# Normalised decay recurrence with residual, then a routed four-expert feed-forward layer

A Trainium2 kernel in raw Bass, and a series of changes to it. Each change is traced through the code, then its result is given.

The first part runs `ITA` = 2 iterations. SP loads row tiles, Pool normalises them, PE transposes them into PSUM banks, ACT takes exponentials and logarithms, and DVE runs the scans and adds the residual into `x1t`. In `rows`, PE transposes `x1t` back through the two `PR` banks (5 and 6) and puts router logits into bank `PL`; ACT copies the rows to `x1`, and DVE takes their statistics and the logits. Radix rounds then pick 512 tokens for each of four experts. For each expert, Pool gathers rows, PE multiplies split high and low halves of weights and activations, ACT applies Gelu, DVE scales, and Pool scatters with add. Counting semaphores order the handovers between engines and between dependent instructions of one engine.

## The inputs

The reference program's inputs, by name, type and shape:

~~~text
x: float32 [8, 256, 512]
ctx_2048: float32 [8, 256, 512]
g_xattn: float32 [1]
g_ffn: float32 [1]
L0_xattn_time_decay: float32 [512]
L0_xattn_time_first: float32 [512]
L0_ffn_Wg: float32 [512, 4]
L0_ffn_bg: float32 [4]
L0_ffn_W1: float32 [4, 512, 2048]
L0_ffn_W2: float32 [4, 2048, 512]
~~~

## The kernel

This version passes the check below. Parts that the changes do not touch are left out, as marked.

~~~python
from contextlib import ExitStack
import numpy as np
import concourse.bass as bass
from concourse import mybir
P = 128
BATCH, SEQ, D = 8, 256, 512
N = BATCH * SEQ
E, H, TOPK = 4, 2048, 2
CAP = N // E
TT = N // P
CT = D // P
HT = H // P
ST = CAP // P
BPT = 4
UN = BPT * P
UPB = 2 * CT
ITA = TT // (2 * BPT)
ROUNDS = 15
FAR = 10000.0
EPS = 1e-5
U_LEAST = -62.0
ALU = mybir.AluOpType
ACT = mybir.ActivationFunctionType
AX = mybir.AxisListType
# ... lines 25 to 29 left out
RMAX = bass.bass_isa.ReduceOp.max
C_ID, C_TRI, C_SLOT, C_TOK, C_TIE, C_RESET, C_RADIX = 0, 128, 256, 768, 784, 800, 928
C_ALL = C_RADIX + 4 * ROUNDS
def constant_table():
    t = np.zeros((P, C_ALL), np.float32)
    t[:, C_ID:C_ID + P] = np.eye(P)
    t[:, C_TRI:C_TRI + P] = np.triu(np.ones((P, P)), 1)
    t[:, C_SLOT:C_SLOT + CAP] = np.arange(CAP) - FAR
    t[:, C_TOK:C_TOK + TT] = np.arange(TT)[None] * P + np.arange(P)[:, None]
    t[:, C_TIE:C_TIE + E * E] = np.tril(np.ones((E, E)), -1).reshape(1, -1)
    t[:, C_RESET:C_RESET + 2 * E * TT] = (np.arange(2 * E * TT) % TT != 0)
    radix = [[j << (2 * (ROUNDS - 1 - r)) for j in range(4)] for r in range(ROUNDS)]
    t[:, C_RADIX:] = np.array(radix, np.int32).reshape(1, -1).view(np.float32)
    return t
def program(nc, x, ctx_in, g_xattn, g_ffn, time_decay, time_first, wg, bg, w1, w2, consts, out):
    xn2_table = nc.dram_tensor("xn2_table", (N, D), F32, kind="Internal").ap()
# ... lines 46 to 53 left out
    with stack:
        def sb(name, shape, dt=F32):
            return stack.enter_context(nc.sbuf_tensor(name, shape, dt))
        def sem(name):
            return stack.enter_context(nc.semaphore(name))
# ... lines 59 to 77 left out
        def take(cols, dt=F32, *dims):
            words = cols * (2 if dt in (F16, BF16) else 4) // 4
            v = arena[:, top[0]:top[0] + words]
            top[0] += words
            return v if dt == F32 else v.bitcast(dt)
        def take4(a, b, c, dt=F32):
            return take(a * b * c, dt).rearrange("p (a b c) -> p a b c", a=a, b=b, c=c)
        def take3(a, b, dt=F32):
            return take(a * b, dt).rearrange("p (a b) -> p a b", a=a, b=b)
# ... lines 87 to 158 left out
        ps = stack.enter_context(nc.psum_tensor("ps", [P, 8, 512], F32))
        PK, PV, PX, PR, PL = [0, 1], [2, 3], 4, [5, 6], 7
        PC, PF, PG, PI = 0, 1, 2, 4
        PH, PY, PT = [0, 1], [2, 3], [4, 5]
# ... lines 163 to 192 left out
        s_x1t = sem("x1t_ready")
        s_row = sem("x1_rows_in_psum")
        s_lgt = sem("logits_in_psum")
        s_bn2 = sem("bn2_done")
        s_mv2 = sem("moments2_ready")
        s_lraw = sem("logits_taken")
        s_x1 = sem("x1_rows_ready")
        s_neg2 = sem("neg2_done")
        s_var2 = sem("var2_done")
# ... lines 202 to 222 left out
        c_toklo = sem("token_lo_ready")
        c_wtop = sem("weight_top_ready")
        c_wmaxed = sem("weight_chunks_reduced")
        c_wall = sem("weight_top_shared")
        c_wpow = sem("weight_power_ready")
        c_wpow2 = sem("weight_power_bounded")
# ... lines 229 to 234 left out
        c_h = sem("h_in_psum")
        c_gelu = sem("gelu_ready")
        c_hhi = sem("h_hi_ready")
        c_hlo = sem("h_lo_ready")
        c_y = sem("y_in_psum")
        c_ysc = sem("yscale_ready")
        c_yscs = sem("yscale_steps")
        c_yout = sem("y_rows_ready")
        c_add = [sem("rows_added_0"), sem("rows_added_1")]
        passed = {name: sem(f"passed_{name}") for name in ("pe", "act", "pool", "dve")}
        def hold(eng, name):
            eng.sem_inc(passed[name], 1)
        def cols(ap):
            return ap.rearrange("p a b -> p (a b)")
        block = stack.enter_context(nc.Block())
        @block.sync
        def _(sp):
            def load_pair(bp):
                b = bp % 2
                if bp >= 2:
                    sp.wait_ge(s_xt, CT * (bp - 1))
                    sp.wait_ge(s_v, CT * (bp - 1))
                    sp.wait_ge(s_xn, BPT * (bp - 1))
                sp.dma_start(x_sb[:, b], x_v[:, BPT * bp:BPT * (bp + 1), :]).then_inc(s_x[b], 16)
                sp.dma_start(c_sb[:, b], c_v[:, BPT * bp:BPT * (bp + 1), :]).then_inc(s_c[b], 16)
# ... lines 260 to 271 left out
            for bp in range(TT // BPT):
                b = bp % 2
                if bp + 2 < TT // BPT:
                    load_pair(bp + 2)
                sp.wait_ge(s_x1, BPT * (bp + 1))
                sp.dma_start(out_v[:, BPT * bp:BPT * (bp + 1), :], x1[:, b]).then_inc(s_x1st[b], 16)
                sp.wait_ge(s_xn2, BPT * (bp + 1))
                sp.dma_start(xn2_v[:, BPT * bp:BPT * (bp + 1), :], xn2[:, b]).then_inc(s_xn2st[b], 16)
# ... lines 280 to 287 left out
        def _(pe):
            pe.wait_ge(s_const, 16 * 7)
            pe.wait_ge(setup_d, 2)
            for k in range(CT):
                last = nc.tensor.matmul(ps[:, PL, 0:E], ones32[:, :], wg_raw[:, k, :], start=k == 0, stop=k == CT - 1)
            last.then_inc(setup_p, 1)
            pe.wait_ge(setup_d, 4)
            with pe.Fori(0, ITA) as it:
                def kv(j):
                    b, ct, bank = j // CT, j % CT, j % 2
                    for t in range(BPT):
                        if ct == 0:
                            pe.wait_ge(s_xn, it * 2 * BPT + b * BPT + t + 1)
                        if t == 0:
                            pe.wait_ge(s_ek, it * UPB + max(j - 1, 0))
                        last = nc.tensor.transpose(ps[:, PK[bank], t * P:(t + 1) * P], xn[:, b, t, ct * P:(ct + 1) * P], ident)
                    last.then_inc(s_k, 1)
                    if ct == 0:
                        pe.wait_ge(s_c[b], (it + 1) * 16)
                    pe.wait_ge(s_m, it * UPB + max(j - 1, 0))
                    pe.wait_ge(s_v0, it * UPB + max(j - 1, 0))
                    for t in range(BPT):
                        last = nc.tensor.transpose(ps[:, PV[bank], t * P:(t + 1) * P], c_sb[:, b, t, ct * P:(ct + 1) * P], ident)
                    last.then_inc(s_v, 1)
                def xt(j):
                    b, ct = j // CT, j % CT
                    pe.wait_ge(s_x1t, it * UPB + j)
                    for t in range(BPT):
                        last = nc.tensor.transpose(ps[:, PX, t * P:(t + 1) * P], x_sb[:, b, t, ct * P:(ct + 1) * P], ident)
                    last.then_inc(s_xt, 1)
                def rows(b):
                    pe.wait_ge(s_x1t, it * UPB + (b + 1) * CT)
                    pe.wait_ge(s_lraw, it * 2 + b)
                    for t in range(BPT):
                        tile = b * BPT + t
                        pe.wait_ge(s_x1, it * 2 * BPT + max(tile - 1, 0))
                        for k in range(CT):
                            last = nc.tensor.transpose(ps[:, PR[t % 2], k * P:(k + 1) * P], x1t[:, k, t * P:(t + 1) * P], ident)
                        last.then_inc(s_row, 1)
                        for k in range(CT):
                            last = nc.tensor.matmul(ps[:, PL, tile * E:(tile + 1) * E], x1t[:, k, t * P:(t + 1) * P],
                                                    wg_c[:, k, :], start=k == 0, stop=k == CT - 1)
                    last.then_inc(s_lgt, 1)
                kv(0)
                for j in range(UPB):
                    if j + 1 < UPB:
# ... lines 334 to 338 left out
            with pe.Fori(0, ROUNDS) as r:
                pe.wait_ge(b_cnt, r + 1)
                nc.tensor.matmul(ps[:, PC, 0:E * 4], ones16[:, :], cnt16[:, :], start=True, stop=True).then_inc(b_cntps, 1)
            pe.wait_ge(b_flags, 2)
            f = flags[:, :, :, :].rearrange("p a e t -> p (a e t)")
            nc.tensor.matmul(ps[:, PF, 0:2 * E * TT], tri16[:, :], f, start=True, stop=True).then_inc(b_prefix, 1)
            nc.tensor.matmul(ps[:, PG, 0:2 * E * TT], ones16[:, :], f, start=True, stop=True).then_inc(b_prefix, 1)
            with pe.Fori(0, E) as e:
                pe.wait_ge(b_taken, e * 2)
                for t in range(TT):
                    pe.wait_ge(b_hot, e * TT + t + 1)
                    for s in range(ST):
                        last = nc.tensor.matmul(ps[:, PI + s, 0:4], hot[:, t % 4, s * P:(s + 1) * P],
                                                vals[:, bass.ds(e, 1), t, :].rearrange("p a c -> p (a c)"),
                                                start=t == 0, stop=t == TT - 1)
                    last.then_inc(b_hotused, 1)
            def tokens(done):
                pe.wait_ge(c_tok, (done + 1) * 16 * ST)
                for k in range(CT):
                    if k >= 2:
                        pe.wait_ge(c_tokhi, done * CT + k - 1)
                        pe.wait_ge(c_toklo, done * CT + k - 1)
                    for s in range(ST):
                        last = nc.tensor.transpose(ps[:, PT[k % 2], s * P:(s + 1) * P], tok[:, s, k * P:(k + 1) * P], ident)
                    last.then_inc(c_tokt, 1)
            def up_product(e):
                pe.wait_ge(c_tokhi, (e + 1) * CT)
                pe.wait_ge(c_toklo, (e + 1) * CT)
                pe.wait_ge(c_w1hi, (e + 1) * CT)
                pe.wait_ge(c_w1lo, (e + 1) * CT)
                hold(pe, "pe")
                with pe.Fori(0, HT // 2) as g:
                    for half in range(2):
                        if half == 0:
                            pe.wait_ge(c_gelu, e * HT + g * 2)
                        else:
                            pe.wait_ge(c_gelu, e * HT + g * 2)
                        at = bass.ds((g * 2 + half) * P, P)
                        n = 0
                        for k in range(CT):
                            for w, t in ((w1_hi, tok_hi), (w1_hi, tok_lo), (w1_lo, tok_hi)):
                                last = nc.tensor.matmul(ps[:, PH[half], :], w[:, k, at], t[:, k, :],
                                                        start=n == 0, stop=n == 3 * CT - 1)
                                n += 1
                        last.then_inc(c_h, 1)
            def down_product(e):
                for s in range(ST):
                    pe.wait_ge(c_yout, e * ST + max(s - 1, 0))
                    for t in range(HT):
                        if s == 0:
# ... lines 389 to 392 left out
                        for n, (h, w) in enumerate(((h_hi, w2_hi), (h_hi, w2_lo), (h_lo, w2_hi))):
                            last = nc.tensor.matmul(ps[:, PY[s % 2], :], h[:, t, s * P:(s + 1) * P], w[:, t, :],
                                                    start=t == 0 and n == 0, stop=t == HT - 1 and n == 2)
                    last.then_inc(c_y, 1)
# ... lines 397 to 404 left out
        def _(act):
            act.wait_ge(s_const, 16 * 7)
            nc.scalar.activation(tgate[:, :], gates[:, :], ACT.Tanh).then_inc(setup_a, 1)
            nc.scalar.preload_act_table_set("natural_log_exp_and_others")
            nc.scalar.activation(chan[:, 0, :], td[:, 0, :], ACT.Exp).then_inc(setup_a, 1)
            act.wait_ge(setup_a, 2)
            nc.scalar.activation(chan[:, 1, :], chan[:, 0, :], ACT.Exp, scale=-1.0).then_inc(setup_a, 1)
            act.wait_ge(setup_d, 5)
            nc.scalar.activation(chan[:, 3, :], chan[:, 2, :], ACT.Exp, scale=-1.0).then_inc(setup_a, 1)
            act.wait_ge(setup_a, 4)
            act.wait_ge(setup_d, 7)
            for k in range(CT):
                v = decay[:, k, :].rearrange("p (b s) -> p b s", b=2)[:, :, 1:SEQ]
                nc.scalar.activation(v, v, ACT.Identity, bias=chan[:, 1, k:k + 1]).then_inc(setup_a, 1)
            with act.Fori(0, ITA) as it:
                def exp_k(j):
                    act.wait_ge(s_k, it * UPB + j + 1)
                    act.wait_ge(s_den, it * UPB + max(j - 1, 0))
                    nc.scalar.activation(ek[:, j % 2, :], ps[:, PK[j % 2], :], ACT.Exp,
                                         bias=chan[:, 4, j % CT:j % CT + 1]).then_inc(s_ek, 1)
                def one_over_den(j):
                    act.wait_ge(s_den, it * UPB + j + 1)
                    act.wait_ge(s_y, it * UPB + max(j - 1, 0))
                    nc.scalar.activation(rden[:, j % 2, :], den[:, j % 2, :], ACT.Ln).then_inc(s_ln, 1)
                    act.wait_ge(s_ln, it * UPB + j + 1)
                    nc.scalar.activation(rden[:, j % 2, :], rden[:, j % 2, :], ACT.Exp, scale=-1.0).then_inc(s_r, 1)
                def take_rows(b):
                    act.wait_ge(s_x1st[b], it * 16)
                    for t in range(BPT):
                        act.wait_ge(s_row, it * 2 * BPT + b * BPT + t + 1)
                        nc.scalar.copy(x1[:, b, t, :], ps[:, PR[t % 2], :]).then_inc(s_x1, 1)
                exp_k(0)
                for j in range(UPB):
# ... lines 438 to 442 left out
                take_rows(1)
            act.wait_ge(b_shift, 1)
            nc.scalar.activation(pex[:, :, :], lg[:, :, :], ACT.Exp).then_inc(b_exp, 1)
            def w1_high(e):
                act.wait_ge(c_down, 2 * e + 1)
                for k in range(CT):
                    nc.scalar.activation(w1_hi[:, k, :], w1_raw[:, k, :], ACT.Copy, scale=down[:, 0:1]).then_inc(c_w1hi, 1)
            def token_high(done):
                for k in range(CT):
                    act.wait_ge(c_tokt, done * CT + k + 1)
                    nc.scalar.copy(tok_hi[:, k, :], ps[:, PT[k % 2], :]).then_inc(c_tokhi, 1)
            def gelu_and_w2(e):
                act.wait_ge(c_down, 2 * e + 2)
                act.wait_ge(c_y, e * ST)
                hold(act, "act")
                with act.Fori(0, HT // 2) as g:
                    for half in range(2):
                        at = g * 2 + half
                        nc.scalar.activation(w2_hi[:, bass.ds(at, 1), :].rearrange("p a d -> p (a d)"),
                                             w2_raw[:, bass.ds(at, 1), :].rearrange("p a d -> p (a d)"),
                                             ACT.Copy, scale=down[:, 1:2]).then_inc(c_w2hi, 1)
                        act.wait_ge(c_h, e * HT + at + 1)
                        act.wait_ge(c_hlo, e * HT + g * 2)
                        nc.scalar.activation(h_f[:, half, :], ps[:, PH[half], :], ACT.Gelu,
                                             scale=up[:, 0:1]).then_inc(c_gelu, 1)
            nc.scalar.preload_act_table(ACT.Gelu)
            for b in range(2):
                act.wait_ge(s_x1st[b], 16 * ITA)
                act.wait_ge(s_xn2st[b], 16 * ITA)
            w1_high(0)
            token_high(0)
            with act.Fori(0, E - 1) as e:
                gelu_and_w2(e)
                token_high(e + 1)
                act.wait_ge(c_h, (e + 1) * HT)
                w1_high(e + 1)
            gelu_and_w2(E - 1)
        @block.gpsimd
        def _(pool):
            nc.gpsimd.memset(mhalf[:, :], -0.5).then_inc(s_mhalf, 1)
            pool.wait_ge(s_mhalf, 1)
            with pool.Fori(0, ITA) as it:
                def moments(b, seen, m, neg, var, rs, s_mv, s_neg, s_var, s_rs):
                    pool.wait_ge(s_mv, it * 2 * BPT + (b + 1) * BPT)
                    pool.wait_ge(seen, it * 2 * BPT)
                    hold(pool, "pool")
                    nc.gpsimd.tensor_scalar(neg[:, b, :], m[:, b, :, 0], -1.0, None, ALU.mult).then_inc(s_neg, 1)
                    nc.gpsimd.tensor_scalar(var[:, b, :], m[:, b, :, 1], EPS, None, ALU.add).then_inc(s_var, 1)
                    pool.wait_ge(s_var, it * 2 + b + 1)
                    nc.gpsimd.tensor_tensor(rs[:, b, :], var[:, b, :], mhalf[:, :], ALU.pow).then_inc(s_rs, 1)
                    pool.wait_ge(s_neg, it * 2 + b + 1)
                    pool.wait_ge(s_rs, it * 2 + b + 1)
                def norm1(b):
                    moments(b, s_xn, mv1, neg1, var1, rs1, s_mv1, s_neg1, s_var1, s_rs1)
                    pool.wait_ge(s_k, it * UPB)
                    hold(pool, "pool")
                    for t in range(BPT):
                        nc.gpsimd.tensor_scalar(xn[:, b, t, :], x_sb[:, b, t, :], neg1[:, b, t:t + 1], rs1[:, b, t:t + 1],
                                                ALU.add, ALU.mult).then_inc(s_xn, 1)
                def norm2(b):
                    moments(b, s_xn2, mv2, neg2, var2, rs2, s_mv2, s_neg2, s_var2, s_rs2)
                    nc.gpsimd.tensor_copy(r2_all[:, bass.ds(it * 2 * BPT + b * BPT, BPT)], rs2[:, b, :]).then_inc(s_r2all, 1)
                    pool.wait_ge(s_xn2st[b], it * 16)
                    for t in range(BPT):
                        pool.wait_ge(s_x1, it * 2 * BPT + b * BPT + t + 1)
                        hold(pool, "pool")
                        nc.gpsimd.tensor_scalar(xn2[:, b, t, :], x1[:, b, t, :], neg2[:, b, t:t + 1], rs2[:, b, t:t + 1],
                                                ALU.add, ALU.mult).then_inc(s_xn2, 1)
                def quotient(j):
                    pool.wait_ge(s_r, it * UPB + j + 1)
                    pool.wait_ge(s_num, it * UPB + j + 1)
                    pool.wait_ge(s_x1t, it * UPB + max(j - 1, 0))
                    nc.gpsimd.tensor_tensor(y_a[:, j % 2, :], num[:, j % 2, :], rden[:, j % 2, :], ALU.mult).then_inc(s_y, 1)
                norm1(0)
                for j in range(UPB):
                    quotient(j)
                    if j == 2:
                        norm1(1)
                    if j == CT + 1:
                        norm2(0)
                norm2(1)
            def share_top(count, m):
                pool.wait_ge(c_wtop, count)
                pool.wait_ge(c_wpow, count - 1)
                hold(pool, "pool")
                nc.gpsimd.partition_all_reduce(wall[:, m:m + 1], wtop[:, m:m + 1], P, RMAX).then_inc(c_wall, 1)
            def gather(e):
                pool.wait_ge(c_idxg, e + 1)
                hold(pool, "pool")
                for s in range(ST):
                    nc.gpsimd.indirect_dma_start(tok[:, s, :], None, xn2_table,
                                                 bass.IndirectOffsetOnAxis(ap=idx_g[:, s:s + 1], axis=0),
                                                 bounds_check=N - 1, compute_op=ALU.bypass).then_inc(c_tok, 16)
            def scatter(e, tiles):
                for s in tiles:
                    pool.wait_ge(c_yout, e * ST + s + 1)
                    if s < 2:
                        for n in range(2):
                            pool.wait_ge(c_add[n], e * 16 * ST // 2)
                    hold(pool, "pool")
                    nc.gpsimd.indirect_dma_start(out_rows, bass.IndirectOffsetOnAxis(ap=idx_s[:, s:s + 1], axis=0),
                                                 y_c[:, s % 2, :], None,
                                                 bounds_check=N - 1, compute_op=ALU.add).then_inc(c_add[s % 2], 16)
            for b in range(2):
                pool.wait_ge(s_xn2st[b], 16 * ITA)
                pool.wait_ge(s_x1st[b], 16 * ITA)
            share_top(1, 0)
            share_top(2, 1)
            gather(0)
            with pool.Fori(0, E - 1) as e:
                pool.wait_ge(c_tokt, (e + 1) * CT)
                gather(e + 1)
                scatter(e, [0])
                share_top(2 * e + 3, 0)
                scatter(e, [1, 2])
                share_top(2 * e + 4, 1)
                scatter(e, [3])
            scatter(E - 1, range(ST))
            for n in range(2):
                pool.wait_ge(c_add[n], E * 16 * ST // 2)
        @block.vector
        def _(dve):
            nc.vector.memset(ones32[:, :], 1.0 / D).then_inc(setup_d, 1)
            nc.vector.memset(ones16[:, :], 1.0).then_inc(setup_d, 1)
            dve.wait_ge(s_const, 16 * 7)
            dve.wait_ge(setup_p, 1)
            nc.vector.tensor_copy(wg_mean[:, :], ps[:, PL, 0:E]).then_inc(setup_d, 1)
            dve.wait_ge(setup_d, 3)
            nc.vector.tensor_tensor(wg_c[:, :, :], wg_raw[:, :, :], wg_mean[:, :].unsqueeze(1).to_broadcast([P, CT, E]),
                                    ALU.subtract).then_inc(setup_d, 1)
            nc.vector.tensor_scalar(chan[:, 2, :], td[:, 1, :], U_LEAST, None, ALU.max).then_inc(setup_d, 1)
            dve.wait_ge(setup_d, 5)
            nc.vector.tensor_scalar(chan[:, 4, :], chan[:, 2, :], 0.0, None, ALU.min).then_inc(setup_d, 1)
# ... lines 576 to 579 left out
            dve.wait_ge(setup_a, 4 + CT)
            with dve.Fori(0, ITA) as it:
                def seqs(ap, first, last):
                    return ap.rearrange("p (b s) -> p b s", b=2)[:, :, first:last]
                def stats(b, landed, least, src, bn, m, s_bn, s_mv, used):
                    dve.wait_ge(used, it * 2 * BPT)
                    for t in range(BPT):
                        dve.wait_ge(landed, least(t))
                        nc.vector.bn_stats(bn[:, b, t, :], src(t)).then_inc(s_bn, 1)
                    dve.wait_ge(s_bn, it * 2 * BPT + (b + 1) * BPT)
                    hold(dve, "dve")
                    for t in range(BPT):
                        nc.vector.bn_aggr(m[:, b, t, :], bn[:, b, t, :]).then_inc(s_mv, 1)
                def stats1(b):
                    dve.wait_ge(s_mv1, it * 2 * BPT)
                    stats(b, s_x[b], lambda t: (it + 1) * 16, lambda t: x_sb[:, b, t, :], bn1, mv1, s_bn1, s_mv1, s_xn)
                def stats2(b):
                    dve.wait_ge(s_mv2, it * 2 * BPT)
                    stats(b, s_x1, lambda t: it * 2 * BPT + b * BPT + t + 1, lambda t: x1[:, b, t, :],
                          bn2, mv2, s_bn2, s_mv2, s_xn2)
                    dve.wait_ge(s_lgt, it * 2 + b + 1)
                    nc.vector.tensor_copy(l_raw[:, bass.ds(it * 2 * BPT + b * BPT, BPT), :].rearrange("p t e -> p (t e)"),
                                          ps[:, PL, b * BPT * E:(b + 1) * BPT * E]).then_inc(s_lraw, 1)
                def recurrence(j):
                    n, ct, u = j % 2, j % CT, it * UPB + j
                    dve.wait_ge(s_ek, u + 1)
                    dve.wait_ge(s_v, u + 1)
                    dve.wait_ge(s_num, u)
                    nc.vector.tensor_tensor(mv[:, n, :], ek[:, n, :], ps[:, PV[n], :], ALU.mult).then_inc(s_m, 1)
                    dve.wait_ge(s_y, it * UPB + max(j - 1, 0))
                    nc.vector.tensor_copy(seqs(num[:, n, :], 0, 1), seqs(ps[:, PV[n], :], 0, 1)).then_inc(s_v0, 1)
                    dve.wait_ge(s_den, u)
                    nc.vector.tensor_tensor_scan(bb[:, 0, :], decay[:, ct, :], ek[:, n, :], 0.0, ALU.mult, ALU.add).then_inc(s_bb, 1)
                    dve.wait_ge(s_m, u + 1)
                    nc.vector.tensor_tensor_scan(aa[:, 0, :], decay[:, ct, :], mv[:, n, :], 0.0, ALU.mult, ALU.add).then_inc(s_aa, 1)
                    dve.wait_ge(s_bb, u + 1)
                    dve.wait_ge(s_ln, it * UPB + max(j - 1, 0))
                    nc.vector.scalar_tensor_tensor(seqs(den[:, n, :], 1, SEQ), seqs(bb[:, 0, :], 0, SEQ - 1), chan[:, 3, ct:ct + 1],
                                                   seqs(ek[:, n, :], 1, SEQ), ALU.mult, ALU.add).then_inc(s_den, 1)
                    dve.wait_ge(s_aa, u + 1)
                    nc.vector.scalar_tensor_tensor(seqs(num[:, n, :], 1, SEQ), seqs(aa[:, 0, :], 0, SEQ - 1), chan[:, 3, ct:ct + 1],
                                                   seqs(mv[:, n, :], 1, SEQ), ALU.mult, ALU.add).then_inc(s_num, 1)
                def residual(j):
                    b, ct, u = j // CT, j % CT, it * UPB + j
                    dve.wait_ge(s_y, u + 1)
                    dve.wait_ge(s_xt, u + 1)
                    dve.wait_ge(s_lgt, it * 2 + b)
                    nc.vector.scalar_tensor_tensor(x1t[:, ct, :], y_a[:, j % 2, :], tgate[:, 0:1], ps[:, PX, :],
                                                   ALU.mult, ALU.add).then_inc(s_x1t, 1)
                stats1(0)
                recurrence(0)
                for j in range(UPB):
                    if j + 1 < UPB:
                        recurrence(j + 1)
                    if j == CT:
                        stats2(0)
                    residual(j)
                    if j == 1:
                        stats1(1)
                stats2(1)
            steps = [0]
            def step(ins):
                steps[0] += 1
                ins.then_inc(b_dve, 1)
                dve.wait_ge(b_dve, steps[0])
            def over_experts(ap):
                return ap.unsqueeze(2).to_broadcast([P, TT, E])
            dve.wait_ge(s_r2all, 2 * ITA)
            dve.wait_ge(s_lraw, 2 * ITA)
            step(nc.vector.tensor_tensor(lg[:, :, :], l_raw[:, :, :], over_experts(r2_all[:, :]), ALU.mult))
            step(nc.vector.tensor_tensor(lg[:, :, :], lg[:, :, :], bg_b[:, :].unsqueeze(1).to_broadcast([P, TT, E]), ALU.add))
# ... lines 651 to 660 left out
            step(nc.vector.tensor_scalar(assigned[:, :, :], assigned[:, :, :], float(TOPK), None, ALU.is_lt))
            step(nc.vector.tensor_reduce(lmax[:, :], lg[:, :, :], AX.X, ALU.max))
            step(nc.vector.tensor_tensor(lg[:, :, :], lg[:, :, :], over_experts(lmax[:, :]), ALU.subtract))
            nc.vector.memset(thr[:, :], 0.0).then_inc(b_shift, 1)
# ... lines 665 to 671 left out
            with dve.Fori(0, ROUNDS) as r:
# ... lines 673 to 684 left out
                dve.wait_ge(b_cntps, r + 1)
                nc.vector.scalar_tensor_tensor(kept[:, :, :], ps[:, PC, 0:E * 4].rearrange("p (e j) -> p e j", e=E), float(CAP),
                                               cand[:, :, :], ALU.is_ge, ALU.mult).then_inc(b_kept, 1)
                dve.wait_ge(b_kept, r + 1)
                nc.vector.tensor_reduce(thr[:, :], kept[:, :, :], AX.X, ALU.max).then_inc(b_thr, 1)
            dve.wait_ge(b_thr, ROUNDS)
            thr_b = thr[:, :].unsqueeze(2).to_broadcast([P, E, TT])
# ... lines 692 to 703 left out
            step(nc.vector.tensor_tensor(pre[:, :], inc[:, :], tot[:, :], ALU.subtract))
            step(nc.vector.tensor_tensor(pre[:, :], pre[:, :], ps[:, PF, 0:2 * E * TT], ALU.add))
            pre4 = pre[:, :].rearrange("p (a e t) -> p a e t", a=2, e=E)
            above = inc[:, :].rearrange("p (a e t) -> p a e t", a=2, e=E)[:, 0, :, TT - 1:TT].to_broadcast([P, E, TT])
# ... lines 708 to 711 left out
            with dve.Fori(0, E) as e:
# ... lines 713 to 719 left out
                dve.wait_ge(b_hotused, (e + 1) * TT)
                lists = ps[:, PI:PI + ST, 0:4]
                nc.vector.tensor_copy(idx[:, bass.ds(e, 1), :].rearrange("p a s -> p (a s)"), lists[:, :, 0]).then_inc(b_taken, 1)
                pl = plist[:, bass.ds(e, 1), :].rearrange("p a s -> p (a s)")
# ... lines 724 to 730 left out
            def gather_index(e):
                nc.vector.tensor_copy(idx_g[:, :], idx[:, bass.ds(e, 1), :].rearrange("p a s -> p (a s)")).then_inc(c_idxg, 1)
            def weight_scale(count, m, raw):
                flat = raw.rearrange("p a b -> p (a b)")
                nc.vector.tensor_reduce(wtop[:, m:m + 1], flat, AX.X, ALU.max, apply_absolute_value=True).then_inc(c_wtop, 1)
                dve.wait_ge(c_wall, count)
                nc.vector.tensor_scalar(wpow[:, m:m + 1].bitcast(I32), wall[:, m:m + 1].bitcast(I32), 0x7F800000, None,
                                        ALU.bitwise_and).then_inc(c_wpow, 1)
                dve.wait_ge(c_wpow, count)
                nc.vector.tensor_scalar(wpow[:, m:m + 1], wpow[:, m:m + 1], 2.0 ** -100, 0.125, ALU.max, ALU.mult).then_inc(c_wpow2, 1)
                dve.wait_ge(c_wpow2, count)
                nc.vector.tensor_copy(up[:, m:m + 1], wpow[:, m:m + 1]).then_inc(c_wpow3, 1)
                nc.vector.reciprocal(down[:, m:m + 1], wpow[:, m:m + 1]).then_inc(c_down, 1)
                dve.wait_ge(c_down, count)
            def w1_low(e):
                for k in range(CT):
                    dve.wait_ge(c_w1hi, e * CT + k + 1)
                    nc.vector.scalar_tensor_tensor(w1_lo[:, k, :], w1_raw[:, k, :], down[:, 0:1], w1_hi[:, k, :],
                                                   ALU.mult, ALU.subtract).then_inc(c_w1lo, 1)
            def token_low(done):
                for k in range(CT):
                    dve.wait_ge(c_tokhi, done * CT + k + 1)
                    nc.vector.tensor_tensor(tok_lo[:, k, :], ps[:, PT[k % 2], :], tok_hi[:, k, :], ALU.subtract).then_inc(c_toklo, 1)
            def halves_of_h_and_w2(e):
                dve.wait_ge(c_y, e * ST)
                hold(dve, "dve")
                with dve.Fori(0, HT // 2) as g:
                    for half in range(2):
                        at = g * 2 + half
                        one = bass.ds(at, 1)
                        def row(ap):
                            return ap[:, one, :].rearrange("p a d -> p (a d)")
                        dve.wait_ge(c_w2hi, e * HT + at + 1)
                        nc.vector.scalar_tensor_tensor(row(w2_lo), row(w2_raw), down[:, 1:2], row(w2_hi),
                                                       ALU.mult, ALU.subtract).then_inc(c_w2lo, 1)
                        dve.wait_ge(c_gelu, e * HT + at + 1)
                        nc.vector.tensor_scalar(row(h_hi), h_f[:, half, :], down[:, 0:1], None, ALU.mult).then_inc(c_hhi, 1)
                        dve.wait_ge(c_hhi, e * HT + at + 1)
                        nc.vector.scalar_tensor_tensor(row(h_lo), h_f[:, half, :], down[:, 0:1], row(h_hi),
                                                       ALU.mult, ALU.subtract).then_inc(c_hlo, 1)
                for n in range(2):
                    dve.wait_ge(c_add[n], e * 16 * ST // 2)
                nc.vector.tensor_copy(idx_s[:, :], idx[:, bass.ds(e, 1), :].rearrange("p a s -> p (a s)")).then_inc(c_ysc, 1)
                nc.vector.tensor_scalar(yscale[:, :], plist[:, bass.ds(e, 1), :].rearrange("p a s -> p (a s)"),
                                        tgate[:, 1:2], up[:, 0:1], ALU.mult, ALU.mult).then_inc(c_yscs, 1)
                dve.wait_ge(c_yscs, 2 * e + 1)
                nc.vector.tensor_scalar(yscale[:, :], yscale[:, :], up[:, 1:2], None, ALU.mult).then_inc(c_yscs, 1)
                dve.wait_ge(c_yscs, 2 * e + 2)
            def take_y(e, s):
                dve.wait_ge(c_y, e * ST + s + 1)
                if s >= 2:
                    dve.wait_ge(c_add[s % 2], e * 16 * ST // 2 + 16 * (s // 2))
                nc.vector.tensor_scalar(y_c[:, s % 2, :], ps[:, PY[s % 2], :], yscale[:, s:s + 1], None, ALU.mult).then_inc(c_yout, 1)
            dve.wait_ge(b_taken, 2 * E)
            gather_index(0)
# ... lines 786 to 794 left out
            with dve.Fori(0, E - 1) as e:
                dve.wait_ge(c_tok, (e + 1) * 16 * ST)
                gather_index(e + 1)
                halves_of_h_and_w2(e)
# ... lines 799 to 811 left out
_INS = ["x", "ctx_2048", "g_xattn", "g_ffn", "L0_xattn_time_decay", "L0_xattn_time_first",
        "L0_ffn_Wg", "L0_ffn_bg", "L0_ffn_W1", "L0_ffn_W2"]
def kernel(**inputs):
# ... lines 815 to 818 left out
    for name in _INS:
        a = np.ascontiguousarray(inputs[name])
        arrays[f"in_{name}"] = a
        args.append(nc.dram_tensor(f"in_{name}", a.shape, mybir.dt.from_np(a.dtype), kind="ExternalInput").ap())
    arrays["in_constants"] = constant_table()
    args.append(nc.dram_tensor("in_constants", (P, C_ALL), F32, kind="ExternalInput").ap())
    args.append(nc.dram_tensor("result", (BATCH, SEQ, D), F32, kind="ExternalOutput").ap())
# ... lines 826 to 829 left out
~~~

## The check

Each version is built for the chip and then run in the instruction-level simulator with its race detector on. The run must end, and the outputs must be finite and agree with the reference within bounds. A version can fail by a data race (a PSUM bank conflict among them), a semaphore race, a deadlock, NaN or inf, wrong values, a read of memory that it has not written, or a refusal by the build. The simulator fills memory that was never written with NaN and refuses most reads of bytes that still belong to an earlier tile.

## Change 1, to the kernel above

~~~diff
--- before.py
+++ after.py
@@ -485,7 +485,6 @@
                 def moments(b, seen, m, neg, var, rs, s_mv, s_neg, s_var, s_rs):
                     pool.wait_ge(s_mv, it * 2 * BPT + (b + 1) * BPT)
                     pool.wait_ge(seen, it * 2 * BPT)
-                    hold(pool, "pool")
                     nc.gpsimd.tensor_scalar(neg[:, b, :], m[:, b, :, 0], -1.0, None, ALU.mult).then_inc(s_neg, 1)
                     nc.gpsimd.tensor_scalar(var[:, b, :], m[:, b, :, 1], EPS, None, ALU.add).then_inc(s_var, 1)
                     pool.wait_ge(s_var, it * 2 + b + 1)
@@ -586,9 +585,8 @@
                     for t in range(BPT):
                         dve.wait_ge(landed, least(t))
                         nc.vector.bn_stats(bn[:, b, t, :], src(t)).then_inc(s_bn, 1)
-                    dve.wait_ge(s_bn, it * 2 * BPT + (b + 1) * BPT)
-                    hold(dve, "dve")
                     for t in range(BPT):
+                        dve.wait_ge(s_bn, it * 2 * BPT + b * BPT + t + 1)
                         nc.vector.bn_aggr(m[:, b, t, :], bn[:, b, t, :]).then_inc(s_mv, 1)
                 def stats1(b):
                     dve.wait_ge(s_mv1, it * 2 * BPT)
@@ -753,7 +751,6 @@
                     nc.vector.tensor_tensor(tok_lo[:, k, :], ps[:, PT[k % 2], :], tok_hi[:, k, :], ALU.subtract).then_inc(c_toklo, 1)
             def halves_of_h_and_w2(e):
                 dve.wait_ge(c_y, e * ST)
-                hold(dve, "dve")
                 with dve.Fori(0, HT // 2) as g:
                     for half in range(2):
                         at = g * 2 + half
~~~

The change drops `hold` from `moments`, `stats` and `halves_of_h_and_w2`, and replaces the one `s_bn` wait before all `bn_aggr` calls with a wait per tile. Two things are to be checked: whether each `bn_aggr` starts only after `bn[:, b, t, :]` is written, and whether the waits that preceded each removed `hold` still order the next instructions without the increment of `passed`.

In `stats` the four `bn_stats` come first, each with `.then_inc(s_bn, 1)`. One iteration holds two halves of `BPT` = 4 tiles, so tile `t` of half `b` brings the count to `it * 8 + b * 4 + t + 1`, the value the new wait asks for. The Trainium skill's page "PSUM — Partial Sum Buffer" calls VectorE's queue strict FIFO, so that count means `bn[:, b, t, :]` is written. All four `bn_stats` stand ahead of the first wait, so each wait is met.

`hold` is `eng.sem_inc(passed[name], 1)`: it raises a counter and blocks nothing. In `moments` the waits on `s_mv` and `seen` still precede both `tensor_scalar` calls, so the half's four `bn_aggr` have landed and `it * 8` earlier normalised tiles are done with `neg`. In `halves_of_h_and_w2`, `dve.wait_ge(c_y, e * ST)` still precedes the `Fori`. `c_y` rises four times per expert, so the matmuls of expert `e - 1` have read `w2_lo`, `h_hi` and `h_lo` before the loop rewrites them.

Verdict: it passes the check.

Result: the version passed the check.

## Change 2, on top of change 1

This one passes the check and is taken as given; some later changes start from it.

~~~diff
--- before.py
+++ after.py
@@ -241,9 +241,6 @@
         c_yscs = sem("yscale_steps")
         c_yout = sem("y_rows_ready")
         c_add = [sem("rows_added_0"), sem("rows_added_1")]
-        passed = {name: sem(f"passed_{name}") for name in ("pe", "act", "pool", "dve")}
-        def hold(eng, name):
-            eng.sem_inc(passed[name], 1)
         def cols(ap):
             return ap.rearrange("p a b -> p (a b)")
         block = stack.enter_context(nc.Block())
@@ -317,10 +314,11 @@
                     last.then_inc(s_xt, 1)
                 def rows(b):
                     pe.wait_ge(s_x1t, it * UPB + (b + 1) * CT)
-                    pe.wait_ge(s_lraw, it * 2 + b)
+                    pe.wait_ge(s_lraw, it * 2)
                     for t in range(BPT):
                         tile = b * BPT + t
                         pe.wait_ge(s_x1, it * 2 * BPT + max(tile - 1, 0))
+                        pe.wait_ge(s_bn2, it * 2 * BPT + max(tile - 1, 0))
                         for k in range(CT):
                             last = nc.tensor.transpose(ps[:, PR[t % 2], k * P:(k + 1) * P], x1t[:, k, t * P:(t + 1) * P], ident)
                         last.then_inc(s_row, 1)
@@ -366,7 +364,6 @@
                 pe.wait_ge(c_toklo, (e + 1) * CT)
                 pe.wait_ge(c_w1hi, (e + 1) * CT)
                 pe.wait_ge(c_w1lo, (e + 1) * CT)
-                hold(pe, "pe")
                 with pe.Fori(0, HT // 2) as g:
                     for half in range(2):
                         if half == 0:
@@ -454,7 +451,6 @@
             def gelu_and_w2(e):
                 act.wait_ge(c_down, 2 * e + 2)
                 act.wait_ge(c_y, e * ST)
-                hold(act, "act")
                 with act.Fori(0, HT // 2) as g:
                     for half in range(2):
                         at = g * 2 + half
@@ -494,7 +490,6 @@
                 def norm1(b):
                     moments(b, s_xn, mv1, neg1, var1, rs1, s_mv1, s_neg1, s_var1, s_rs1)
                     pool.wait_ge(s_k, it * UPB)
-                    hold(pool, "pool")
                     for t in range(BPT):
                         nc.gpsimd.tensor_scalar(xn[:, b, t, :], x_sb[:, b, t, :], neg1[:, b, t:t + 1], rs1[:, b, t:t + 1],
                                                 ALU.add, ALU.mult).then_inc(s_xn, 1)
@@ -504,7 +499,6 @@
                     pool.wait_ge(s_xn2st[b], it * 16)
                     for t in range(BPT):
                         pool.wait_ge(s_x1, it * 2 * BPT + b * BPT + t + 1)
-                        hold(pool, "pool")
                         nc.gpsimd.tensor_scalar(xn2[:, b, t, :], x1[:, b, t, :], neg2[:, b, t:t + 1], rs2[:, b, t:t + 1],
                                                 ALU.add, ALU.mult).then_inc(s_xn2, 1)
                 def quotient(j):
@@ -523,11 +517,9 @@
             def share_top(count, m):
                 pool.wait_ge(c_wtop, count)
                 pool.wait_ge(c_wpow, count - 1)
-                hold(pool, "pool")
                 nc.gpsimd.partition_all_reduce(wall[:, m:m + 1], wtop[:, m:m + 1], P, RMAX).then_inc(c_wall, 1)
             def gather(e):
                 pool.wait_ge(c_idxg, e + 1)
-                hold(pool, "pool")
                 for s in range(ST):
                     nc.gpsimd.indirect_dma_start(tok[:, s, :], None, xn2_table,
                                                  bass.IndirectOffsetOnAxis(ap=idx_g[:, s:s + 1], axis=0),
@@ -538,7 +530,6 @@
                     if s < 2:
                         for n in range(2):
                             pool.wait_ge(c_add[n], e * 16 * ST // 2)
-                    hold(pool, "pool")
                     nc.gpsimd.indirect_dma_start(out_rows, bass.IndirectOffsetOnAxis(ap=idx_s[:, s:s + 1], axis=0),
                                                  y_c[:, s % 2, :], None,
                                                  bounds_check=N - 1, compute_op=ALU.add).then_inc(c_add[s % 2], 16)
~~~

## Change 3, on top of change 2

~~~diff
--- before.py
+++ after.py
@@ -524,8 +524,8 @@
                     nc.gpsimd.indirect_dma_start(tok[:, s, :], None, xn2_table,
                                                  bass.IndirectOffsetOnAxis(ap=idx_g[:, s:s + 1], axis=0),
                                                  bounds_check=N - 1, compute_op=ALU.bypass).then_inc(c_tok, 16)
-            def scatter(e, tiles):
-                for s in tiles:
+            def scatter(e):
+                for s in range(ST):
                     pool.wait_ge(c_yout, e * ST + s + 1)
                     if s < 2:
                         for n in range(2):
@@ -536,18 +536,18 @@
             for b in range(2):
                 pool.wait_ge(s_xn2st[b], 16 * ITA)
                 pool.wait_ge(s_x1st[b], 16 * ITA)
-            share_top(1, 0)
+            share_first = True
+            pool.wait_ge(c_wtop, 1)
+            nc.gpsimd.partition_all_reduce(wall[:, 0:1], wtop[:, 0:1], P, RMAX).then_inc(c_wall, 1)
             share_top(2, 1)
             gather(0)
             with pool.Fori(0, E - 1) as e:
                 pool.wait_ge(c_tokt, (e + 1) * CT)
                 gather(e + 1)
-                scatter(e, [0])
                 share_top(2 * e + 3, 0)
-                scatter(e, [1, 2])
                 share_top(2 * e + 4, 1)
-                scatter(e, [3])
-            scatter(E - 1, range(ST))
+                scatter(e)
+            scatter(E - 1)
             for n in range(2):
                 pool.wait_ge(c_add[n], E * 16 * ST // 2)
         @block.vector
@@ -584,7 +584,7 @@
                     stats(b, s_x[b], lambda t: (it + 1) * 16, lambda t: x_sb[:, b, t, :], bn1, mv1, s_bn1, s_mv1, s_xn)
                 def stats2(b):
                     dve.wait_ge(s_mv2, it * 2 * BPT)
-                    stats(b, s_x1, lambda t: it * 2 * BPT + b * BPT + t + 1, lambda t: x1[:, b, t, :],
+                    stats(b, s_row, lambda t: it * 2 * BPT + b * BPT + t + 1, lambda t: ps[:, PR[t % 2], :],
                           bn2, mv2, s_bn2, s_mv2, s_xn2)
                     dve.wait_ge(s_lgt, it * 2 + b + 1)
                     nc.vector.tensor_copy(l_raw[:, bass.ds(it * 2 * BPT + b * BPT, BPT), :].rearrange("p t e -> p (t e)"),
~~~

The change makes `stats2` read rows from `ps` after `s_row`, and moves every `scatter` of an expert behind both `share_top` calls. Two things are to be checked: whether the DVE's `weight_scale` calls reach `c_wtop` without a `take_y` that awaits `c_add` from a later `scatter`, and whether the `s_bn2` wait keeps `rows` from overwriting a `PR` bank before `bn_stats` reads it.

`share_top(2 * e + 3, 0)` waits for `c_wtop`, which `weight_scale` raises. `take_y(e, 2)` waits for `c_add[0]` at `e * 32 + 16`, raised by a `scatter` that now follows both `share_top` calls. Pool enters this part only once `s_xn2st[b]` reaches 32, behind every `stats2`, so `stats2` is met first.

For the `PR` banks, `rows` at tile n ≥ 1 waits for `s_bn2` of `it * 8 + n - 1`. The same bank's previous tile is n - 2, and its `bn_stats` is number n - 1, so PE rewrites only what DVE has read.

ACT reads these banks too. At `it` = `b` = `t` = 0, `take_rows` copies `PR[0]`, bank 5, once `s_row` is 1, and `bn_stats` now reads bank 5 once `s_row` is 1. Before it, DVE's waits on `s_ek`, `s_ln` and `s_y` follow exponentials and logarithms; the copies raise `s_x1`, which `stats2` no longer awaits. The Trainium skill's PSUM page counts two engines reading one bank and quadrant as a collision. Nothing orders the two reads: a data race.

Verdict: it fails with a data race.

Result: the version failed with a data race.

~~~text
PsumBankConflict: PSUM bank conflict (core 0): DVE READ(ps) and the earlier Activation READ(ps) both use PSUM bank 5, partitions 0-31, and nothing orders them: the earlier instruction is Activation instruction #25 and engine DVE is only synchronized with Activation instructions through #22. Two engines may not access one 2048-byte PSUM bank within the same 32-partition quadrant at the same time, reads included and whether or not their bytes overlap (here partitions 0-127 on Activation and 0-127 on DVE): the bank is one single-ported RAM per partition and the hardware does not arbitrate. On trn2 the NEFF runs to completion and NRT reports TRAINIUM_NC_ERROR_TYPE_PSUM_COLLISION (NRT_EXEC_COMPLETED_WITH_ERR, code 1004), a colliding read can return corrupted data and a colliding Activation or DVE write is mostly dropped; measured for every pairing of a PE write, an Activation read or write and a DVE read or write in one block, clean across quadrants and across banks. Order the two with a semaphore wait, or put them on different banks. (neuron-cc's scheduler fences such pairs, in a pass concourse does not run; Tile serializes the accesses to each PSUM bank.)
[cut]
~~~

## Change 4, on top of change 1

~~~diff
--- before.py
+++ after.py
@@ -485,6 +485,7 @@
                 def moments(b, seen, m, neg, var, rs, s_mv, s_neg, s_var, s_rs):
                     pool.wait_ge(s_mv, it * 2 * BPT + (b + 1) * BPT)
                     pool.wait_ge(seen, it * 2 * BPT)
+                    hold(pool, "pool")
                     nc.gpsimd.tensor_scalar(neg[:, b, :], m[:, b, :, 0], -1.0, None, ALU.mult).then_inc(s_neg, 1)
                     nc.gpsimd.tensor_scalar(var[:, b, :], m[:, b, :, 1], EPS, None, ALU.add).then_inc(s_var, 1)
                     pool.wait_ge(s_var, it * 2 + b + 1)
@@ -593,7 +594,7 @@
                     stats(b, s_x[b], lambda t: (it + 1) * 16, lambda t: x_sb[:, b, t, :], bn1, mv1, s_bn1, s_mv1, s_xn)
                 def stats2(b):
                     dve.wait_ge(s_mv2, it * 2 * BPT)
-                    stats(b, s_x1, lambda t: it * 2 * BPT + b * BPT + t + 1, lambda t: x1[:, b, t, :],
+                    stats(b, s_row, lambda t: it * 2 * BPT + b * BPT + t + 1, lambda t: ps[:, PR[t % 2], :],
                           bn2, mv2, s_bn2, s_mv2, s_xn2)
                     dve.wait_ge(s_lgt, it * 2 + b + 1)
                     nc.vector.tensor_copy(l_raw[:, bass.ds(it * 2 * BPT + b * BPT, BPT), :].rearrange("p t e -> p (t e)"),
@@ -751,6 +752,7 @@
                     nc.vector.tensor_tensor(tok_lo[:, k, :], ps[:, PT[k % 2], :], tok_hi[:, k, :], ALU.subtract).then_inc(c_toklo, 1)
             def halves_of_h_and_w2(e):
                 dve.wait_ge(c_y, e * ST)
+                hold(dve, "dve")
                 with dve.Fori(0, HT // 2) as g:
                     for half in range(2):
                         at = g * 2 + half
~~~

The change makes `stats2` read rows from `ps` after `s_row` instead of `x1` after `s_x1`, and restores two `hold` calls. Two things are to be checked: whether ACT's `take_rows` and DVE's `bn_stats` may read one `PR` bank with no wait between them, and whether the waits in `rows` keep PE from rewriting a `PR` bank until `bn_stats` has read it.

`take_rows` copies `ps[:, PR[t % 2], :]` once `s_row` reaches `it * 8 + b * 4 + t + 1`. `stats2` now hands `stats` the same semaphore, count and bank, and its wait on `s_x1` is gone. No wait separates the two reads, and the Trainium skill's PSUM page counts two engines reading one bank and quadrant as a collision. That is one fault.

`rows(0)` puts tiles 0 and 2 into `PR[0]`, bank 5. Before tile 2, PE waits for `s_x1` of `it * 8 + 1`, raised by ACT's copy of tile 0; `s_lraw` of `it * 2` concerns earlier iterations. Neither counts a `bn_stats` of this one. `residual(3)` releases `rows(0)` through `s_x1t`, while DVE still has `recurrence(5)` ahead of `stats2(0)`.

PE is therefore free to write tile 2 into bank 5 before DVE reads tile 0 there, and `s_row` of `it * 8 + 1` orders DVE only behind tile 0's transposes. That write follows ACT's copy of tile 0, and where it lands before DVE's read, that read conflicts with it as well: a data race.

Verdict: it fails with a data race.

Result: the version failed with a data race.

~~~text
PsumBankConflict: PSUM bank conflict (core 0): DVE READ(ps) and the earlier PE WRITE(ps) both use PSUM bank 5, partitions 0-31, and nothing orders them: the earlier instruction is PE instruction #92 and engine DVE is only synchronized with PE instructions through #76. Two engines may not access one 2048-byte PSUM bank within the same 32-partition quadrant at the same time, reads included and whether or not their bytes overlap (here partitions 0-127 on PE and 0-127 on DVE): the bank is one single-ported RAM per partition and the hardware does not arbitrate. On trn2 the NEFF runs to completion and NRT reports TRAINIUM_NC_ERROR_TYPE_PSUM_COLLISION (NRT_EXEC_COMPLETED_WITH_ERR, code 1004), a colliding read can return corrupted data and a colliding Activation or DVE write is mostly dropped; measured for every pairing of a PE write, an Activation read or write and a DVE read or write in one block, clean across quadrants and across banks. Order the two with a semaphore wait, or put them on different banks. (neuron-cc's scheduler fences such pairs, in a pass concourse does not run; Tile serializes the accesses to each PSUM bank.)
[cut]
~~~

## Change 5, on top of change 2

~~~diff
--- before.py
+++ after.py
@@ -318,7 +318,6 @@
                     for t in range(BPT):
                         tile = b * BPT + t
                         pe.wait_ge(s_x1, it * 2 * BPT + max(tile - 1, 0))
-                        pe.wait_ge(s_bn2, it * 2 * BPT + max(tile - 1, 0))
                         for k in range(CT):
                             last = nc.tensor.transpose(ps[:, PR[t % 2], k * P:(k + 1) * P], x1t[:, k, t * P:(t + 1) * P], ident)
                         last.then_inc(s_row, 1)
@@ -524,8 +523,8 @@
                     nc.gpsimd.indirect_dma_start(tok[:, s, :], None, xn2_table,
                                                  bass.IndirectOffsetOnAxis(ap=idx_g[:, s:s + 1], axis=0),
                                                  bounds_check=N - 1, compute_op=ALU.bypass).then_inc(c_tok, 16)
-            def scatter(e, tiles):
-                for s in tiles:
+            def scatter(e):
+                for s in range(ST):
                     pool.wait_ge(c_yout, e * ST + s + 1)
                     if s < 2:
                         for n in range(2):
@@ -536,18 +535,18 @@
             for b in range(2):
                 pool.wait_ge(s_xn2st[b], 16 * ITA)
                 pool.wait_ge(s_x1st[b], 16 * ITA)
-            share_top(1, 0)
+            share_first = True
+            pool.wait_ge(c_wtop, 1)
+            nc.gpsimd.partition_all_reduce(wall[:, 0:1], wtop[:, 0:1], P, RMAX).then_inc(c_wall, 1)
             share_top(2, 1)
             gather(0)
             with pool.Fori(0, E - 1) as e:
                 pool.wait_ge(c_tokt, (e + 1) * CT)
                 gather(e + 1)
-                scatter(e, [0])
                 share_top(2 * e + 3, 0)
-                scatter(e, [1, 2])
                 share_top(2 * e + 4, 1)
-                scatter(e, [3])
-            scatter(E - 1, range(ST))
+                scatter(e)
+            scatter(E - 1)
             for n in range(2):
                 pool.wait_ge(c_add[n], E * 16 * ST // 2)
         @block.vector
@@ -584,7 +583,7 @@
                     stats(b, s_x[b], lambda t: (it + 1) * 16, lambda t: x_sb[:, b, t, :], bn1, mv1, s_bn1, s_mv1, s_xn)
                 def stats2(b):
                     dve.wait_ge(s_mv2, it * 2 * BPT)
-                    stats(b, s_x1, lambda t: it * 2 * BPT + b * BPT + t + 1, lambda t: x1[:, b, t, :],
+                    stats(b, s_row, lambda t: it * 2 * BPT + b * BPT + t + 1, lambda t: ps[:, PR[t % 2], :],
                           bn2, mv2, s_bn2, s_mv2, s_xn2)
                     dve.wait_ge(s_lgt, it * 2 + b + 1)
                     nc.vector.tensor_copy(l_raw[:, bass.ds(it * 2 * BPT + b * BPT, BPT), :].rearrange("p t e -> p (t e)"),
@@ -620,11 +619,11 @@
                 for j in range(UPB):
                     if j + 1 < UPB:
                         recurrence(j + 1)
-                    if j == CT:
-                        stats2(0)
                     residual(j)
                     if j == 1:
                         stats1(1)
+                    if j == CT:
+                        stats2(0)
                 stats2(1)
             steps = [0]
             def step(ins):
~~~

The change drops the `s_bn2` wait from `rows`, points `stats2` at `ps`, moves `stats2(0)` after `residual(CT)`, and puts both `share_top` calls before `scatter`. Two things are to be checked: whether `rows` rewrites a `PR` bank only after `bn_stats` has read it, and whether DVE can supply `c_wtop` for both `share_top` calls before any `scatter` of that expert raises `c_add`.

`residual(4)` has `b` = 1 and waits for `s_lgt` of `it * 2 + 1`, raised by the last matmul of `rows(0)`. With `stats2(0)` behind it, all four tiles of half 0 have passed through the `PR` banks before the first `bn_stats`. Tiles 0 and 2 share `PR[0]`, bank 5, and tile 2's transposes wait for ACT's copy of tile 0, `s_x1` of `it * 8 + 1`, and for no `bn_stats` of this iteration. The read meant for tile 0 finds tile 2's rows.

ACT copies tile 2 from bank 5 once `s_row` reaches `it * 8 + 3`. DVE's link to these copies is `s_lgt`, and before it PE's tile 3 waited for `s_x1` of `it * 8 + 2`, which covers tiles 0 and 1. So ACT's copy of tile 2 and DVE's first `bn_stats` read bank 5 unordered, a collision between two engines on one bank. Wrong statistics show only when outputs are compared, so the data race is met first.

The `share_top` calls in the loop wait for `c_wtop` ahead of `scatter(e)`. Pool reaches them only after `s_xn2st[b]` is 32, behind all of `stats2`, where the race already stands.

Verdict: it fails with a data race.

Result: the version failed with a data race.

~~~text
PsumBankConflict: PSUM bank conflict (core 0): DVE READ(ps) and the earlier Activation READ(ps) both use PSUM bank 5, partitions 0-31, and nothing orders them: the earlier instruction is Activation instruction #27 and engine DVE is only synchronized with Activation instructions through #26. Two engines may not access one 2048-byte PSUM bank within the same 32-partition quadrant at the same time, reads included and whether or not their bytes overlap (here partitions 0-127 on Activation and 0-127 on DVE): the bank is one single-ported RAM per partition and the hardware does not arbitrate. On trn2 the NEFF runs to completion and NRT reports TRAINIUM_NC_ERROR_TYPE_PSUM_COLLISION (NRT_EXEC_COMPLETED_WITH_ERR, code 1004), a colliding read can return corrupted data and a colliding Activation or DVE write is mostly dropped; measured for every pairing of a PE write, an Activation read or write and a DVE read or write in one block, clean across quadrants and across banks. Order the two with a semaphore wait, or put them on different banks. (neuron-cc's scheduler fences such pairs, in a pass concourse does not run; Tile serializes the accesses to each PSUM bank.)
[cut]
~~~
